# A change to a kernel

A Trainium2 kernel in Tile for eight cores. Each change is traced through the code before it is run; then its result is given, and at the end why.

## The inputs

From the reference program:

~~~python
kernel_name = 'mk_early_fusion_d1_tok_img1024_r4_6f1664'
~~~

The reference program's inputs, by name, type and shape, before any split over the cores:

~~~text
x: bfloat16 [16, 512, 256, 4]
txt: bfloat16 [16, 128, 256]
L0_tok_weight: bfloat16 [256, 4]
L0_tok_weighted_sum: bfloat16 [256, 256]
L0_attn_Wq: bfloat16 [256, 256]
L0_attn_bq: bfloat16 [256]
L0_attn_Wk: bfloat16 [256, 256]
L0_attn_bk: bfloat16 [256]
L0_attn_Wv: bfloat16 [256, 256]
L0_attn_bv: bfloat16 [256]
L0_attn_Wo: bfloat16 [256, 256]
L0_attn_bo: bfloat16 [256]
L0_ffn_sim_matrix: bfloat16 [256, 16]
L0_ffn_gates: bfloat16 [16]
L0_ffn_q_proj: bfloat16 [16, 256, 128]
L0_ffn_k_proj: bfloat16 [16, 256, 128]
L0_ffn_v_proj: bfloat16 [16, 256, 128]
L0_ffn_o_proj: bfloat16 [16, 128, 256]
~~~

## The kernel

This version passes the check below. Lines that stand in the diff are not repeated here, as marked.

~~~python
import numpy as np
from concourse import bass, mybir
from concourse.libnrt import PhysicalAddress, get_dma_mask_from_physical, logical_to_physical_core_id
from concourse.masks import make_identity
ACT = mybir.ActivationFunctionType
OP = mybir.AluOpType
AX = mybir.AxisListType
F32 = mybir.dt.float32
BF = mybir.dt.bfloat16
CORES = ("core_a", "core_b", "hbm")
NB = 2
NT = 5
P = 128
def input_shard_spec():
    return {"x": (CORES, None, None, None), "txt": (CORES, None, None)}
def kernel(tc, ins, outs):
    nc = tc.nc
    out = outs[0]
    x, txt = ins["x"], ins["txt"]
    recv = nc.dram_tensor("recv", [8 * NB, NT * P, 256], BF)
    wdr = nc.dram_tensor("wdr", [NB * NT, 16 * P], BF)
# ... lines 22 to 28 stand in the diff
            return pp.tile([P, 2, 512], F32, tag="s", name="s")
        def acc():
            return pp.tile([P, 512], F32, tag="acc", name="acc", bufs=1)
        def mbank():
            return pp.tile([P, 512], F32, tag="m", name="m", bufs=2)
        def tbank(shape, dt=BF):
            return pp.tile(shape, dt, tag="t", name="t", bufs=1)
        xs = {(b, t): two_k(f"x{b}{t}") for b in range(NB) for t in range(4)}
        txts = cp.tile([P, NB, 256], BF, name="txts")
        stage = four_k("stage")
        ws_n = stage[:, 0:512].rearrange("p (h i) -> p h i", h=2)
        wbc = stage[:, 512:1536]
        wnat = four_k("wnat")
        wn = {n: wnat[:, 512 * i:512 * i + 512].rearrange("p (h i) -> p h i", h=2) for i, n in enumerate("qkvo")}
        def load_x(b, t):
            nc.sync.dma_start(out=xs[b, t][:], in_=x[b, t * P:(t + 1) * P, :, :].rearrange("p i d -> p (i d)"))
        def load_w(n):
            nc.scalar.dma_start(out=wn[n], in_=ins[f"L0_attn_W{n}"][:, :].rearrange("(h p) i -> p h i", p=P))
        ident = cp.tile([P, P], BF, name="ident")
        make_identity(nc, ident[:])
        nc.sync.dma_start(out=ws_n, in_=ins["L0_tok_weighted_sum"][:, :].rearrange("(h p) i -> p h i", p=P))
        nc.scalar.dma_start(out=wbc, in_=ins["L0_tok_weight"][:, :].rearrange("o d -> (o d)").partition_broadcast(P))
        load_x(0, 0)
        load_w("o")
        load_x(0, 1)
        bv = cp.tile([P, 2], BF, name="bv")
        nc.scalar.dma_start(out=bv[:], in_=ins["L0_attn_bv"][:].rearrange("(h p) -> p h", p=P))
        bo = cp.tile([P, 256], BF, name="bo")
        nc.scalar.dma_start(out=bo[:], in_=ins["L0_attn_bo"][:].partition_broadcast(P))
        load_x(0, 2)
        nc.scalar.dma_start(out=txts[:], in_=txt[:, :, :].rearrange("b p c -> p b c"))
        load_x(0, 3)
        for n in "qkv":
            load_w(n)
        brow = wp.tile([P, 8, P], BF, name="brow", tag="xw", bufs=5)[0:1, :, :].rearrange("p a c -> p (a c)").rearrange("p (n h d) -> p n h d", n=2, d=32)
        nc.vector.memset(brow[:, 0, :, :], 0.0)
        nc.vector.memset(brow[:, 1, :, :], 1.0)
        for n in range(2):
            nc.sync.dma_start(out=brow[:, n, :, 0:16], in_=ins["L0_attn_b" + "qk"[n]][:].rearrange("(o h d) -> o h d", o=1, d=16))
        for t in range(4):
            load_x(1, t)
        sim = cp.tile([P, 2, 16], BF, name="sim")
        nc.sync.dma_start(out=sim[:], in_=ins["L0_ffn_sim_matrix"][:, :].rearrange("(p h) e -> p h e", p=P))
        gt = cp.tile([P, 16], BF, name="gt")
        nc.sync.dma_start(out=gt[:], in_=ins["L0_ffn_gates"][:].partition_broadcast(P))
        wq, wk, wv = (cp.tile([P, 16, 2, 128], BF, name=f"moe_{n}") for n in "qkv")
        wo = cp.tile([P, 16, 256], BF, name="moe_o")
        for n, w in (("q", wq), ("k", wk), ("v", wv)):
            nc.sync.dma_start(out=w[:], in_=ins[f"L0_ffn_{n}_proj"][:, :, :].rearrange("e (p h) c -> p e h c", p=P))
        nc.sync.dma_start(out=wo[:], in_=ins["L0_ffn_o_proj"][:, :, :].rearrange("e h c -> h e c"))
        onesf = cp.tile([P, P], F32, name="onesf")
        nc.vector.memset(onesf[:], 1.0)
        mj = cp.tile([P, 4], F32, name="mj")
        nc.vector.memset(mj[:], 0.0)
        for j in range(4):
            nc.vector.memset(mj[32 * j:32 * j + 32, j:j + 1], 1.0)
        mhalf = cp.tile([P, 16], F32, name="mhalf")
        nc.gpsimd.memset(mhalf[:], -0.5)
# ... lines 87 to 96 stand in the diff
                for oh in range(2):
                    nc.tensor.transpose(ps[:, ch, oh, :], src[:, oh, ch * P:(ch + 1) * P], ident[:])
            eng(dst_view, ps)
        wc = four_k("wc")[:].rearrange("p (a d o) -> p a d o", a=2, d=4)
        wsT = cp.tile([P, 2, 256], BF, name="wsT")
        transposed(ws_n, wsT, lambda d, ps: nc.vector.tensor_copy(d[:], ps[:].rearrange("p a b c -> p a (b c)")))
        wbv = wbc.rearrange("p (o d) -> p d o", d=4)
        for ih in range(2):
            for d in range(4):
# ... lines 106 to 112 stand in the diff
        b2 = cp.tile([P, 256], F32, name="b2")
        simf = cp.tile([P, 2, 16], F32, name="simf")
        sn = cp.tile([P, 2, 16], BF, name="sn")
        snn = cp.tile([P, 16], F32, name="snn")
        sig = cp.tile([P, 16], F32, name="sig")
        hb = cp.tile([P, NB, NT, 256], F32, name="hb")
        xn1T = cp.tile([P, NB, 2, NT * P], BF, name="xn1T")
# ... lines 120 to 139 stand in the diff
            nc.vector.tensor_scalar(va[:, 0:1], mv[:, 1:2], 1e-5, None, op0=OP.add)
            if norm:
                nc.vector.tensor_scalar(va[:, 1:2], mv[:, 1:2], 256.0, 1e-36, op0=OP.mult, op1=OP.max)
# ... lines 143 to 155 stand in the diff
            n = 1
            for d in rhs.shape[1:]:
                n *= d
            nc.tensor.matmul(out_, lhsT=lhsT, rhs=rhs, start=start, stop=stop)
            now[0] += max(n, 64) / 1950.0 + 0.003
        def tp(out_, in_):
            nc.tensor.transpose(out_, in_, ident[:])
            now[0] += P / 1950.0 + 0.003
        def take(tag):
            free[tag].sort()
            return free[tag].pop(0)
        def give(tag, after=0.0, n=1):
            free[tag] += [now[0] + after] * n
        def on_act(cost):
            act[0] = max(act[0], now[0] + 0.25) + cost
            return act[0] - now[0]
        def on_dve(cost, start=0.2):
            dve[0] = max(dve[0], now[0] + start) + cost
            return dve[0] - now[0] + 0.1
        def ready_at(w):
            t = 0.0
            for item in w:
                if isinstance(item, float):
                    t = max(t, item)
                elif isinstance(item, tuple) or item == "prep":
                    if item not in done:
                        return None
                    t = max(t, done[item])
                else:
                    if not free[item]:
                        return None
                    t = max(t, min(free[item]))
            return t
        def run(procs):
            procs = [[g, ()] for g in procs]
            while procs:
                best, first = None, None
                for p in procs:
                    t = ready_at(p[1])
                    if t is None:
                        continue
                    if t <= now[0]:
                        best = p
                        break
                    if first is None or t < first:
                        first = t
                if best is None:
                    assert first is not None, [p[1] for p in procs]
                    now[0] = first
                    continue
                try:
                    best[1] = tuple(next(best[0]))
                except StopIteration:
                    procs.remove(best)
        def after(us):
            return now[0] + us
        def prep():
            for n, dst in (("o", woT), ("q", wqkT[0]), ("k", wqkT[1]), ("v", wvT)):
                yield ["m"]
                take("m")
                ps = mbank()[:].bitcast(BF)[:, 0:512].rearrange("p (a b c) -> p a b c", a=2, b=2)
                for ch in range(2):
                    for oh in range(2):
                        tp(ps[:, ch, oh, :], wn[n][:, oh, ch * P:(ch + 1) * P])
                for ch in range(2):
                    if n in "qk":
                        nc.scalar.copy(dst[:, ch, :, 0:16], ps[:, ch, :, :].rearrange("p a (h d) -> p (a h) d", d=16))
                    else:
                        nc.scalar.copy(dst[:, ch, :], ps[:, ch, :, :].rearrange("p a c -> p (a c)"))
                give("m", on_act(0.5))
                if n == "o":
                    yield ["acc", act[0] + 0.1]
                    take("acc")
                    ps = acc()
                    for ch in range(2):
                        mm(ps[:, 0:256], bv[:, ch:ch + 1].to_broadcast([P, P]), woT[:, ch, :], ch == 0, ch == 1)
                    nc.vector.tensor_add(b2[:], ps[:, 0:256], bo[:])
                    done[("b2",)] = now[0]
                    give("acc", on_dve(0.35))
                    yield ["acc"]
                    take("acc")
                    ps = acc()
                    for n in range(2):
                        for g in range(4):
                            mm(ps[:, 4 * n + g:4 * n + g + 1], brow[0:1, n, 4 * g:4 * g + 4, :].rearrange("p a c -> p (a c)"),
                               brow[0:1, 1, 0, 31:32], True, True)
                    nc.vector.tensor_copy(bqkf[:].rearrange("p a b -> p (a b)"), ps[:, 0:8])
                    give("acc", on_dve(0.1))
            done["prep"] = after(on_act(0.0))
        def prep_router():
            nc.vector.tensor_mul(simf[:], sim[:], sim[:])
            yield ["acc"]
            take("acc")
            ps = acc()
            for ch in range(2):
                mm(ps[:, 0:16], onesf[:], simf[:, ch, :], ch == 0, ch == 1)
            nc.vector.tensor_scalar(snn[:], ps[:, 0:16], 1e-24, None, op0=OP.max)
            give("acc", on_dve(0.1))
            nc.gpsimd.tensor_tensor(snn[:], snn[:], mhalf[:], op=OP.pow)
            nc.vector.tensor_mul(sn[:], sim[:], snn[:].unsqueeze(1).to_broadcast([P, 2, 16]))
            nc.scalar.activation(sig[:], gt[:], ACT.Tanh, scale=0.5)
            nc.vector.tensor_scalar(sig[:], sig[:], 0.5, 0.5, op0=OP.mult, op1=OP.add)
            done[("router",)] = after(4.0)
        def tok(b, t):
            if t < 4:
                tag = "t" if b else "s"
                yield [tag]
                take(tag)
                pt = tbank([P, 8, P])[:] if b else pp.tile([P, 2048], BF, tag="s", name="sx")[:, 0:1024].rearrange("p (a c) -> p a c", a=8)
                xv = xs[b, t][:].rearrange("p (h i d) -> p h d i", h=2, d=4)
                for ih in range(2):
                    for d in range(4):
                        tp(pt[:, ih * 4 + d, :], xv[:, ih, d, :])
                xT = wp.tile([P, 8, P], BF, name="xT", tag="xw", bufs=5)
                nc.scalar.copy(xT[:, 0:4, :], pt[:, 0:4, :])
                nc.vector.tensor_copy(xT[:, 4:8, :], pt[:, 4:8, :])
                lat = max(on_act(0.5), on_dve(0.35))
                give(tag, lat)
                give("pT")
                yield ["m", after(lat), ("b2",)]
                take("m")
                ph = mbank()
                for k in range(8):
                    mm(ph[:, 0:256], xT[:, k, :], wc[:, k // 4, k % 4, :], k == 0, k == 7)
                h = ph[:, 0:256]
            else:
                yield [("b2",)]
                h = txts[:, b, :]
            xn = wp.tile([P, 256], BF, name="xn1", bufs=4)
            norm_tile(h, xn[:])
            on_dve(0.5)
            dve[0] += 0.5
            lat = on_dve(0.5) + 0.4
            nc.vector.tensor_add(hb[:, b, t, :], h, b2[:])
            if t < 4:
                give("m", on_dve(0.35))
            yield ["t", after(lat)]
            take("t")
            pt = tbank([P, 2, P])
            for ch in range(2):
                tp(pt[:, ch, :], xn[:, ch * P:(ch + 1) * P])
            nc.scalar.copy(xn1T[:, b, :, t * P:(t + 1) * P], pt[:])
            lat = on_act(0.3)
            give("t", lat)
            done["tok", b, t] = after(lat)
            if b == 1 and all(("tok", b, i) in done for i in range(NT)):
                give("wb")
        def qkv(b):
            yield ["prep"] + [("tok", b, t) for t in range(NT)]
            for n in range(2):
                for g in range(4):
                    yield ["s"]
                    take("s")
                    ps = bank2()
                    pf = ps[:].rearrange("p a c -> p (a c)")
                    for lo, hi in ((0, 512), (512, 640)):
                        for ch in range(2):
# ... lines 313 to 322 stand in the diff
                ps = mbank()
                for ch in range(2):
# ... lines 325 to 400 stand in the diff
            for h in range(16):
                for kt in range(t + 1):
                    mm(pv[:, h, :], pT[b, t, h // 8, kt][:, h // 4 % 2, h % 4, :], v[:, b, kt, h, :], kt == 0, kt == t)
# ... lines 404 to 413 stand in the diff
            yield [after(lat), "t"]
            take("t")
# ... lines 416 to 422 stand in the diff
            yield [after(lat), "acc"]
            take("acc")
# ... lines 425 to 434 stand in the diff
            pt = tbank([P, 2, P])
# ... lines 436 to 442 stand in the diff
            yield [after(lat), "acc", ("router",)]
            take("acc")
# ... lines 445 to 476 stand in the diff
            take("t")
# ... lines 478 to 492 stand in the diff
                xT = xT2[b, t]
# ... lines 494 to 501 stand in the diff
                    ps = mbank()
                    for i in range(32):
                        if i % 8 == 0 and i:
                            yield []
                        a, m = wt[:, i // 2, i % 2, :], xw[i // 8][:, i // 2 % 4, i % 2, :]
                        if n == 2:
                            a, m = m, a
                        mm(ps[:, 0:P], a, m, i == 0, i == 31)
# ... lines 510 to 516 stand in the diff
            take("s")
            ps = bank2()
            pf = ps[:].rearrange("p a c -> p (a c)")
            for lo, hi in ((0, 512), (512, 640)):
                mm(pf[:, lo:hi], fq[:, b, t * P:(t + 1) * P], fk[:, b, lo:hi], True, True)
            m = wp.tile([P, 1], F32, name="fm")
            nc.vector.tensor_reduce(m[:], pf[:, 0:640], axis=AX.X, op=OP.max)
            nc.vector.tensor_scalar(m[:], m[:], -sc, None, op0=OP.mult)
            pr = wp.tile([P, 640], BF, name="pr")
            rsum = wp.tile([P, 1], F32, name="rsum", bufs=4)
            nc.scalar.activation(pr[:], pf[:, 0:640], ACT.Exp, scale=sc, bias=m[:], accum_out=rsum[:])
            nc.vector.reciprocal(rsum[:], rsum[:])
            lat = on_dve(0.8) + 0.9
            give("s", lat)
            yield [after(lat + 0.1), "t"]
            take("t")
            pt = tbank([P, NT, P])
            for kt in range(NT):
                tp(pt[:, kt, :], pr[:, kt * P:(kt + 1) * P])
            fpT = wp.tile([P, NT, P], BF, name="fpT")
            nc.scalar.copy(fpT[:], pt[:])
            give("t", 1.1)
            yield [after(1.2), "acc"]
            take("acc")
            po = acc()
            for kt in range(NT):
                mm(po[:, 0:P], fv[:, b, kt, :], fpT[:, kt, :], kt == 0, kt == NT - 1)
# ... lines 544 to 562 stand in the diff
        def routes(arm, r):
            base = arm.logical - arm.logical % 8
            dst = logical_to_physical_core_id(base, arm.node_id_4)
            mask = get_dma_mask_from_physical(logical_to_physical_core_id(base + r, arm.node_id_4), dst)
            return [i for i in range(16) if mask >> i & 1][:4], PhysicalAddress.from_phys(dst, node_id=arm.node_id_4)
        def send(c, s, b, t0, t1):
            for arm in tc.SwitchCoreId([mybir.EngineType.Pool], n=128):
                r = arm.logical % 8
                if r:
                    eng, pa = routes(arm, r)
                    c.remote_dma(recv[r * NB + b, t0 * P:t1 * P, :].rearrange("(t p) c -> p t c", p=P),
                                 outs_sb[:, b, t0:t1, :], remote_sem=c.sems[s], pid=pa.pnc, routing_id=pa.rid,
                                 dma_engine_mask=sum(1 << i for i in eng))
                elif s == 0:
                    c.wait_entry_barrier(synchronizes=[recv[:, :, :]])
        def collect(c, pieces):
            for arm in tc.SwitchCoreId([mybir.EngineType.Pool, mybir.EngineType.SP], n=128):
                for s, b, t0, t1 in pieces if arm.logical % 8 == 0 else ():
                    c.wait_inc(c.sems[s], sum(len(routes(arm, r)[0]) for r in range(1, 8)), acquire=[recv[:, :, :]])
                    tok = slice(t0 * P, t1 * P)
                    nc.sync.dma_start(out=out[:, :, :].rearrange("(r b) t c -> r b t c", b=NB)[1:8, b, tok, :],
                                      in_=recv[:, :, :].rearrange("(r b) t c -> r b t c", b=NB)[1:8, b, tok, :])
        def sends(c, s_, b, t0, t1):
            yield [("out", b, t) for t in range(t0, t1)]
            send(c, s_, b, t0, t1)
            done["sent", s_] = after(6.0)
        def collects(c, pieces):
            yield [("sent", p[0]) for p in pieces]
            collect(c, pieces)
        with tc.collective(replica_groups=[list(range(8))], sems=5, shared_outs=[recv[:, :, :]]) as c:
            with tc.manual_schedule(engines={mybir.EngineType.PE}):
# ... lines 594 to 600 stand in the diff
            collect(c, [(t, 1, 0 if t == 1 else t, t + 1) for t in range(1, NT)])
~~~

## The check

Each version is built for the chip and then run in the instruction-level simulator with its race detector on. The run must end, and the outputs must be finite and agree with the reference within bounds. A version can fail by a data race, a semaphore race, a deadlock, NaN or inf, wrong values, a read of memory that it has not written, or a refusal by the build. The simulator fills memory that was never written with NaN and refuses most reads of bytes that still belong to an earlier tile. Tile gives a tile its slot at its first write; tiles of one tag take their slots in the order in which the code first writes them, while other ready work may be reordered; a deadlock over slots is found when the kernel is built.

## Change 1, to the kernel above

~~~diff
--- before.py
+++ after.py
@@ -22,7 +22,7 @@
     with tc.sbuf_pool(name="const", bufs=1) as cp, tc.sbuf_pool(name="work", bufs=2) as wp, \
             tc.psum_pool(name="ps", bufs=2) as pp:
         def two_k(name):
-            return wp.tile([P, 1024], BF, name=name, tag="pT", bufs=16)
+            return wp.tile([P, 1024], BF, name=name, tag="pT", bufs=13)
         def four_k(name):
             return wp.tile([P, 2048], BF, name=name, tag="wb", bufs=7)
         def bank2():
@@ -87,10 +87,10 @@
         io16 = cp.tile([P, 16], F32, name="io16")
         nc.gpsimd.iota(io16[:], pattern=[[1, 16]], base=0, channel_multiplier=0, allow_small_or_imprecise_dtypes=True)
         warm = pp.tile([P, 512], F32, tag="acc", name="warm", bufs=1)
-        wsrc = cp.tile([P, 512], BF, name="wsrc")
-        nc.vector.memset(wsrc[:], 0.0)
+        wsrc = two_k("wsrc")
+        nc.vector.memset(wsrc[:, 0:512], 0.0)
         for _ in range(16):
-            nc.tensor.matmul(warm[:], lhsT=wsrc[:, 0:P], rhs=wsrc[:], start=True, stop=True)
+            nc.tensor.matmul(warm[:], lhsT=wsrc[:, 0:P], rhs=wsrc[:, 0:512], start=True, stop=True)
         def transposed(src, dst_view, eng):
             ps = tbank([P, 2, 2, P])
             for ch in range(2):
@@ -106,7 +106,7 @@
                 nc.vector.tensor_mul(wc[:, ih, d, :], wsT[:, ih, :], wbv[:, d, :])
         wqkT = [cp.tile([P, 2, 16, 32], BF, name=f"w{n}T") for n in "qk"]
         for w in wqkT:
-            nc.gpsimd.memset(w[:], 0.0)
+            nc.vector.memset(w[:, :, :, 16:32], 0.0)
         wvT = cp.tile([P, 2, 256], BF, name="wvT")
         woT = cp.tile([P, 2, 256], BF, name="woT")
         bqkf = cp.tile([P, 2, 4], F32, name="bqkf")
@@ -120,20 +120,26 @@
         qkT = cp.tile([P, NB, 2, 4, NT * P], BF, name="qkT")
         qT, kT = (qkT[:, :, n, :, :] for n in range(2))
         v = cp.tile([P, NB, NT, 16, 17], BF, name="v")
-        nc.gpsimd.memset(v[:], 1.0)
+        nc.gpsimd.memset(v[:, :, :, :, 16:17], 1.0)
         neg = cp.tile([P, P], F32, name="neg")
         nc.gpsimd.memset(neg[:], 0.0)
         nc.gpsimd.affine_select(out=neg[:], in_=neg[:], compare_op=OP.is_ge, fill=-1e30, base=0, pattern=[[-1, P]], channel_multiplier=1)
-        ab = cp.tile([P, 2, NB, 4], F32, name="ab")
+        h2 = cp.tile([P, NB, NT, 256], F32, name="h2")
+        sums = cp.tile([P, NB, NT, 16], F32, name="sums")
         fq = cp.tile([P, NB, NT * P], BF, name="fq")
         fk = cp.tile([P, NB, NT * P], BF, name="fk")
         fv = cp.tile([P, NB, NT, P], BF, name="fv")
         outs_sb = cp.tile([P, NB, NT, 256], BF, name="outs_sb")
+        redoing = [False]
+        def wt_(shape, dt, name, bufs=2):
+            if redoing[0]:
+                return wp.tile(shape, dt, name=name + "_r", bufs=1)
+            return wp.tile(shape, dt, name=name, bufs=bufs)
         def norm_tile(src, dst, norm=False):
-            st = wp.tile([P, 6], F32, name="st", bufs=4)
-            mv = wp.tile([P, 2], F32, name="mv", bufs=4)
-            va = wp.tile([P, 2], F32, name="va", bufs=4)
-            rs = wp.tile([P, 2], F32, name="rs", bufs=4)
+            st = wt_([P, 6], F32, name="st", bufs=4)
+            mv = wt_([P, 2], F32, name="mv", bufs=4)
+            va = wt_([P, 2], F32, name="va", bufs=4)
+            rs = wt_([P, 2], F32, name="rs", bufs=4)
             nc.vector.bn_stats(st[:], src)
             nc.vector.bn_aggr(mv[:], st[:])
             n = 1 + norm
@@ -143,13 +149,13 @@
             nc.gpsimd.tensor_tensor(rs[:, 0:n], va[:, 0:n], mhalf[:, 0:n], op=OP.pow)
             nc.vector.tensor_scalar(dst, src, mv[:, 0:1], rs[:, 0:1], op0=OP.subtract, op1=OP.mult)
             if norm:
-                rn = wp.tile([P, 1], F32, name="rn", bufs=4)
+                rn = wt_([P, 1], F32, name="rn", bufs=4)
                 nc.vector.tensor_scalar(rn[:], rs[:, 1:2], va[:, 0:1], rs[:, 0:1], op0=OP.mult, op1=OP.mult)
                 nc.vector.tensor_scalar(rn[:], rn[:], 1e12, None, op0=OP.min)
                 return rn
         now = [0.0]
         done = {}
-        free = {"s": [0.0, 0.0], "acc": [0.0], "t": [0.0], "m": [0.0, 0.0], "pT": [0.0] * 8, "wb": [0.0] * 4}
+        free = {"s": [0.0, 0.0], "acc": [0.0], "t": [0.0], "m": [0.0, 0.0], "pT": [0.0] * 5, "wb": [0.0] * 4}
         act = [0.0]
         dve = [0.0]
         def mm(out_, lhsT, rhs, start, stop):
@@ -313,10 +319,8 @@
                             mm(pf[:, lo:hi], wqkT[n][:, ch, 4 * g:4 * g + 4, :].rearrange("p a c -> p (a c)"), xn1T[:, b, ch, lo:hi], ch == 0, ch == 1)
                     dst = (qT, kT)[n][:, b, g, :]
                     nc.scalar.activation(dst, pf[:, 0:640], ACT.Identity, bias=bqkf[:, n, g:g + 1])
-                    nc.vector.tensor_reduce(ab[:, n, b, g:g + 1], dst, axis=AX.X, op=OP.max, apply_absolute_value=True)
                     lat = on_act(0.7)
                     give("s", lat)
-                    on_dve(0.75, lat)
             for t in range(NT):
                 yield ["m"]
                 take("m")
@@ -325,76 +329,93 @@
                     mm(ps[:, 0:256], xn1T[:, b, ch, t * P:(t + 1) * P], wvT[:, ch, :], ch == 0, ch == 1)
                 nc.vector.tensor_copy(v[:, b, t, :, 0:16], ps[:, 0:256].rearrange("p (h d) -> p h d", d=16))
                 give("m", on_dve(0.35))
-            nc.vector.tensor_mul(ab[:, 0, b, :], ab[:, 0, b, :], ab[:, 1, b, :])
-            hd = wp.tile([P, 4, 4], F32, name="hd")
-            nc.vector.tensor_mul(hd[:], ab[:, 0, b, :].unsqueeze(2).to_broadcast([P, 4, 4]), mj[:].unsqueeze(1).to_broadcast([P, 4, 4]))
-            yield [after(on_dve(0.2)), "acc"]
+            done["q", b] = after(0.8)
+        def true_max(b):
+            for qt in range(NT):
+                nk = (qt + 1) * P
+                mx = wp.tile([P, 4, 4, 32], BF, name="mx", bufs=1)
+                nc.vector.memset(mx[:], 0.0)
+                for h in range(16):
+                    g, j = h // 4, h % 4
+                    qh = wp.tile([P, P], BF, name="qh")
+                    nc.vector.tensor_scalar(qh[:], qT[:, b, g, qt * P:nk], mj[:, j:j + 1], None, op0=OP.mult)
+                    ps = bank2()
+                    pf = ps[:].rearrange("p a c -> p (a c)")
+                    for lo, hi in ((0, min(nk, 512)), (512, nk)):
+                        if lo < hi:
+                            nc.tensor.matmul(pf[:, lo:hi], lhsT=qh[:], rhs=kT[:, b, g, lo:hi], start=True, stop=True)
+                    nc.vector.tensor_add(pf[:, nk - P:nk], pf[:, nk - P:nk], neg[:])
+                    nc.vector.tensor_reduce(mx[:, g, j, 16:17], pf[:, 0:nk], axis=AX.X, op=OP.max, negate=True)
+                pt = tbank([P, 4, P])
+                for g in range(4):
+                    nc.tensor.transpose(pt[:, g, :], mx[:, g, :, :].rearrange("p a c -> p (a c)"), ident[:])
+                nc.vector.tensor_add(qT[:, b, :, qt * P:nk], qT[:, b, :, qt * P:nk], pt[:])
+        def checked(b):
+            yield [("sum", b, t) for t in range(NT)] + ["acc"]
             take("acc")
             ps = acc()
-            mm(ps[:, 0:16], onesf[:], hd[:].rearrange("p a b -> p (a b)"), True, True)
-            bd = wp.tile([P, 1], F32, name="bd")
-            nc.vector.tensor_reduce(bd[:], ps[:, 0:16], axis=AX.X, op=OP.max)
+            mn = wp.tile([P, 2], F32, name="mn")
+            ok = wp.tile([P, 1], F32, name="ok")
+            sm = sums[:, b, :, :].rearrange("p t h -> p (t h)")
+            nc.vector.tensor_reduce(mn[:, 0:1], sm, axis=AX.X, op=OP.max)
+            nc.vector.tensor_reduce(mn[:, 1:2], sm, axis=AX.X, op=OP.min)
+            nc.vector.tensor_scalar(ok[:], mn[:, 0:1], 1e30, None, op0=OP.is_lt)
+            nc.vector.scalar_tensor_tensor(ok[:], in0=mn[:, 1:2], scalar=1e-30, in1=ok[:], op0=OP.is_gt, op1=OP.mult)
+            mm(ps[:, 0:1], onesf[:], ok[:], True, True)
             fl = wp.tile([P, 1], mybir.dt.int32, name="fl")
-            nc.vector.tensor_scalar(fl[:], bd[:], 300.0, None, op0=OP.is_le)
-            lat = on_dve(0.2)
-            give("acc", lat)
-            yield [after(lat + 0.3)]
-            fix(b, fl)
-            done["q", b] = after(0.3)
-        def fix(b, fl):
-            safe = nc.values_load(fl[0:1, 0:1], engines=[mybir.EngineType.PE, mybir.EngineType.DVE], min_val=0, max_val=1)
+            nc.vector.tensor_scalar(fl[:], ps[:, 0:1], P - 0.5, None, op0=OP.is_gt)
+            give("acc", 2.0)
+            yield [after(2.0), ("proj", b), "acc"]
+            safe = nc.values_load(fl[0:1, 0:1], min_val=0, max_val=1)
             with tc.If(safe < 1):
-                for qt in range(NT):
-                    nk = (qt + 1) * P
-                    mx = wp.tile([P, 4, 4, 32], BF, name="mx", bufs=1)
-                    nc.vector.memset(mx[:], 0.0)
-                    for h in range(16):
-                        g, j = h // 4, h % 4
-                        qh = wp.tile([P, P], BF, name="qh")
-                        nc.vector.tensor_scalar(qh[:], qT[:, b, g, qt * P:nk], mj[:, j:j + 1], None, op0=OP.mult)
-                        ps = bank2()
-                        pf = ps[:].rearrange("p a c -> p (a c)")
-                        for lo, hi in ((0, min(nk, 512)), (512, nk)):
-                            if lo < hi:
-                                nc.tensor.matmul(pf[:, lo:hi], lhsT=qh[:], rhs=kT[:, b, g, lo:hi], start=True, stop=True)
-                        nc.vector.tensor_add(pf[:, nk - P:nk], pf[:, nk - P:nk], neg[:])
-                        nc.vector.tensor_reduce(mx[:, g, j, 16:17], pf[:, 0:nk], axis=AX.X, op=OP.max, negate=True)
-                    pt = tbank([P, 4, P])
-                    for g in range(4):
-                        nc.tensor.transpose(pt[:, g, :], mx[:, g, :, :].rearrange("p a c -> p (a c)"), ident[:])
-                    nc.vector.tensor_add(qT[:, b, :, qt * P:nk], qT[:, b, :, qt * P:nk], pt[:])
+                keep = now[0], act[0], dve[0], dict(free), dict(done)
+                now[0] = act[0] = dve[0] = 0.0
+                free.update({"s": [0.0, 0.0], "acc": [0.0], "t": [0.0], "m": [0.0, 0.0], "pT": [0.0] * 5, "wb": [0.0] * NT})
+                for k in [k for k in done if len(k) > 2 and k[1] == b and k[0] in ("exp", "w", "sum")]:
+                    del done[k]
+                redoing[0] = True
+                true_max(b)
+                run([scores(b)] + [chain(b, t) for t in range(NT)] + [moe(b)])
+                redoing[0] = False
+                now[0], act[0], dve[0], old, olddone = keep
+                free.update(old)
+                done.clear()
+                done.update(olddone)
+            done["moe", b] = after(0.3)
         pT = {}
         def scores(b):
             yield [("q", b)]
             for qt in range(NT):
-                qz = wp.tile([P, 4, 4, P], BF, name="qz", bufs=3)
+                qz = wp.tile([P, 4, 4, P], BF, name="qz", bufs=2)
                 for j in range(4):
-                    eng = nc.vector
-                    eng.tensor_scalar(qz[:, :, j, :], qT[:, b, :, qt * P:(qt + 1) * P], mj[:, j:j + 1], None, op0=OP.mult)
-                lat = on_dve(0.85)
+                    nc.vector.tensor_scalar(qz[:, :, j, :], qT[:, b, :, qt * P:(qt + 1) * P], mj[:, j:j + 1], None, op0=OP.mult)
+                lat = on_dve(1.1)
                 if qt == 0:
                     yield [after(lat)]
-                for kt in reversed(range(qt + 1)):
-                    for gp in range(2):
-                        yield ["s", "pT"]
-                        take("s")
-                        take("pT")
-                        ps = bank2()
-                        for gg in range(2):
-                            g = 2 * gp + gg
-                            mm(ps[:, gg, :], kT[:, b, g, kt * P:(kt + 1) * P], qz[:, g, :, :].rearrange("p j q -> p (j q)"), True, True)
-                        dst = two_k("pT")[:]
-                        pT[b, qt, gp, kt] = dst.rearrange("p (g j q) -> p g j q", g=2, j=4)
-                        nc.scalar.activation(dst, ps[:].rearrange("p a c -> p (a c)"), ACT.Exp, scale=0.25)
-                        if kt == qt:
-                            nc.gpsimd.affine_select(out=dst, in_=dst, compare_op=OP.is_ge, fill=0.0, base=0,
-                                                    pattern=[[0, 8], [1, P]], channel_multiplier=-1)
-                        give("s", on_act(0.91) + 0.1)
-                done["exp", b, qt] = act[0] + (1.3 if qt == 0 else 0.2)
+                units = [(kt, gp) for kt in reversed(range(qt + 1)) for gp in range(2)]
+                if redoing[0]:
+                    units.sort(key=lambda u: u[1])
+                for kt, gp in units:
+                    yield ["s", "pT"]
+                    take("s")
+                    take("pT")
+                    ps = bank2()
+                    for gg in range(2):
+                        g = 2 * gp + gg
+                        mm(ps[:, gg, :], kT[:, b, g, kt * P:(kt + 1) * P], qz[:, g, :, :].rearrange("p j q -> p (j q)"), True, True)
+                    dst = (wp.tile([P, 1024], BF, name="pTr", tag="xw", bufs=5) if redoing[0] else two_k("pT"))[:]
+                    pT[b, qt, gp, kt] = dst.rearrange("p (g j q) -> p g j q", g=2, j=4)
+                    nc.scalar.activation(dst, ps[:].rearrange("p a c -> p (a c)"), ACT.Exp, scale=0.25)
+                    if kt == qt:
+                        nc.gpsimd.affine_select(out=dst, in_=dst, compare_op=OP.is_ge, fill=0.0, base=0,
+                                                pattern=[[0, 8], [1, P]], channel_multiplier=-1)
+                    give("s", on_act(0.91) + 0.1)
+                    if kt == (qt if redoing[0] and qt == 0 else 0):
+                        done["exp", b, qt, gp] = act[0] + (1.3 if qt == 0 else 0.2)
         wb = {}
         xT2 = {}
         def chain(b, t):
-            yield [("exp", b, t), "acc"]
+            yield [("exp", b, t, 0), "acc"]
             take("acc")
             po = acc()
             pv = po[:, 0:272].rearrange("p (h d) -> p h d", d=17)
@@ -404,10 +425,12 @@
                 if h % 8 == 7:
                     give("pT", 0.1, t + 1)
                 if h % 4 == 3 and h < 15:
-                    yield []
-            rc = wp.tile([P, 16, 1], F32, name="rc")
+                    yield [("exp", b, t, 1)] if h == 7 else []
+            rc = wt_([P, 16, 1], F32, name="rc")
             nc.vector.reciprocal(rc[:], pv[:, :, 16:17])
-            at = wp.tile([P, 256], BF, name="at")
+            nc.vector.tensor_copy(sums[:, b, t, :].unsqueeze(2), pv[:, :, 16:17])
+            done["sum", b, t] = after(0.8)
+            at = wt_([P, 256], BF, name="at")
             nc.vector.tensor_mul(at[:].rearrange("p (h d) -> p h d", d=16), pv[:, :, 0:16], rc[:].to_broadcast([P, 16, 16]))
             lat = on_dve(0.5)
             give("acc", lat)
@@ -416,7 +439,7 @@
             pt = tbank([P, 2, P])
             for ch in range(2):
                 tp(pt[:, ch, :], at[:, ch * P:(ch + 1) * P])
-            aT = wp.tile([P, 2, P], BF, name="aT")
+            aT = wt_([P, 2, P], BF, name="aT")
             nc.vector.tensor_copy(aT[:], pt[:])
             lat = on_dve(0.2)
             give("t", lat)
@@ -425,10 +448,10 @@
             ph = acc()
             for ch in range(2):
                 mm(ph[:, 0:256], aT[:, ch, :], woT[:, ch, :], ch == 0, ch == 1)
-            nc.vector.tensor_add(hb[:, b, t, :], ph[:, 0:256], hb[:, b, t, :])
+            nc.vector.tensor_add(h2[:, b, t, :], ph[:, 0:256], hb[:, b, t, :])
             give("acc", on_dve(0.35))
-            xn = wp.tile([P, 256], BF, name="xn2")
-            n2 = norm_tile(hb[:, b, t, :], xn[:], norm=True)
+            xn = wt_([P, 256], BF, name="xn2")
+            n2 = norm_tile(h2[:, b, t, :], xn[:], norm=True)
             on_dve(0.6)
             yield [after(on_dve(0.6, 2.0)), "t"]
             take("t")
@@ -436,7 +459,7 @@
             xv = xn[:].rearrange("p (c h) -> p h c", h=2)
             for ch in range(2):
                 tp(pt[:, ch, :], xv[:, ch, :])
-            xT = xT2[b, t] = wp.tile([P, 2, P], BF, name="xn2T", bufs=10)
+            xT = xT2[b, t] = xT2[b, t] if redoing[0] else wp.tile([P, 2, P], BF, name="xn2T", bufs=10)
             nc.vector.tensor_copy(xT[:], pt[:])
             lat = on_dve(0.2)
             give("t", lat)
@@ -445,32 +468,32 @@
             pl = acc()
             for ch in range(2):
                 mm(pl[:, 0:16], xT[:, ch, :], sn[:, ch, :], ch == 0, ch == 1)
-            lg = wp.tile([P, 16], F32, name="lg")
+            lg = wt_([P, 16], F32, name="lg")
             nc.vector.scalar_tensor_tensor(lg[:], in0=pl[:, 0:16], scalar=n2[:], in1=sig[:], op0=OP.mult, op1=OP.subtract)
             give("acc", on_dve(0.15))
-            m8 = wp.tile([P, 8], F32, name="m8")
-            i8 = wp.tile([P, 8], mybir.dt.uint32, name="i8")
+            m8 = wt_([P, 8], F32, name="m8")
+            i8 = wt_([P, 8], mybir.dt.uint32, name="i8")
             nc.vector.max_with_indices(m8[:], i8[:], lg[:])
-            ie = wp.tile([P, 2], F32, name="ie")
+            ie = wt_([P, 2], F32, name="ie")
             nc.vector.tensor_copy(ie[:], i8[:, 0:2])
-            fb = wp.tile([P, 16], F32, name="fb")
-            f2 = wp.tile([P, 16], F32, name="f2")
+            fb = wt_([P, 16], F32, name="fb")
+            f2 = wt_([P, 16], F32, name="f2")
             nc.vector.tensor_scalar(f2[:], io16[:], ie[:, 1:2], None, op0=OP.is_equal)
             nc.vector.scalar_tensor_tensor(fb[:], in0=io16[:], scalar=ie[:, 0:1], in1=f2[:], op0=OP.is_equal, op1=OP.add)
-            ia = wp.tile([P, 1], F32, name="ia")
+            ia = wt_([P, 1], F32, name="ia")
             nc.vector.tensor_scalar(ia[:], m8[:, 0:1], 0.0, None, op0=OP.is_le)
-            mk = wp.tile([P, 16], F32, name="mk")
+            mk = wt_([P, 16], F32, name="mk")
             nc.vector.tensor_scalar(mk[:], lg[:], 0.0, None, op0=OP.is_gt)
             nc.vector.scalar_tensor_tensor(mk[:], in0=fb[:], scalar=ia[:], in1=mk[:], op0=OP.mult, op1=OP.add)
-            gm = wp.tile([P, 1], F32, name="gm")
+            gm = wt_([P, 1], F32, name="gm")
             nc.vector.tensor_scalar(gm[:], m8[:, 0:1], 0.0, -1.0, op0=OP.max, op1=OP.mult)
             nc.vector.tensor_scalar(lg[:], lg[:], 0.0, None, op0=OP.max)
             nc.scalar.activation(lg[:], lg[:], ACT.Exp, bias=gm[:])
-            ws = wp.tile([P, 1], F32, name="ws")
-            we = wp.tile([P, 16], F32, name="we")
+            ws = wt_([P, 1], F32, name="ws")
+            we = wt_([P, 16], F32, name="we")
             nc.vector.scalar_tensor_tensor(we[:], in0=lg[:], scalar=1.0, in1=mk[:], op0=OP.mult, op1=OP.mult, accum_out=ws[:])
             nc.vector.reciprocal(ws[:], ws[:])
-            wbf = wp.tile([P, 16], BF, name="wbf")
+            wbf = wt_([P, 16], BF, name="wbf", bufs=10)
             nc.vector.tensor_scalar(wbf[:], we[:], ws[:], None, op0=OP.mult)
             on_dve(1.0)
             yield [after(on_dve(0.3, 2.8) + 0.3), "t", "wb"]
@@ -478,15 +501,17 @@
             take("wb")
             pw = tbank([16, P])
             tp(pw[:], wbf[:])
-            wt = wp.tile([16, P], BF, name="wt")
+            wt = wt_([16, P], BF, name="wt")
             nc.vector.tensor_copy(wt[:], pw[:])
             give("t", on_dve(0.15))
             i = b * NT + t
             nc.sync.dma_start(out=wdr[i, :].rearrange("(e t) -> e t", e=16), in_=wt[:])
-            w = wb[b, t] = four_k("wb")[:].rearrange("p (e t) -> p e t", e=16)
+            w = wb[b, t] = wb[b, t] if redoing[0] else four_k("wb")[:].rearrange("p (e t) -> p e t", e=16)
             nc.sync.dma_start(out=w.rearrange("p e t -> p (e t)"), in_=wdr[i, :].partition_broadcast(P))
             done["w", b, t] = after(8.5)
         def moe(b):
+            if b and not redoing[0]:
+                yield [("moe", 0)]
             for t in range(NT):
                 yield [("w", b, t)]
                 w = wb[b, t]
@@ -494,8 +519,8 @@
                 xw = []
                 for i in range(4):
                     xw.append(wp.tile([P, 4, 2, P], BF, name="xw", bufs=5))
-                    nc.vector.tensor_mul(xw[i][:], xT[:].unsqueeze(1).to_broadcast([P, 4, 2, P]), w[:, 4 * i:4 * i + 4, :].unsqueeze(2).to_broadcast([P, 4, 2, P]))
-                yield [after(on_dve(2.4))]
+                    (nc.gpsimd if i == 3 else nc.vector).tensor_mul(xw[i][:], xT[:].unsqueeze(1).to_broadcast([P, 4, 2, P]), w[:, 4 * i:4 * i + 4, :].unsqueeze(2).to_broadcast([P, 4, 2, P]))
+                yield [after(on_dve(1.8))]
                 for n, wt in enumerate((wq, wk, wv)):
                     yield ["m"]
                     take("m")
@@ -510,7 +535,7 @@
                     dst = fv[:, b, t, :] if n == 2 else (fq, fk)[n][:, b, t * P:(t + 1) * P]
                     nc.scalar.copy(dst, ps[:, 0:P])
                     give("m", 0.6)
-            done["moe", b] = after(0.6)
+            done["proj", b] = after(0.6)
         sc = float(1.0 / np.sqrt(128.0))
         def ffn(b, t):
             yield [("moe", b), "s"]
@@ -544,19 +569,20 @@
             oT = wp.tile([P, P], BF, name="oT")
             nc.scalar.copy(oT[:], po[:, 0:P])
             give("acc", 0.6)
-            ow = wp.tile([P, 16, P], BF, name="ow", bufs=2)
+            ow = []
             for i in range(2):
-                (nc.gpsimd if i else nc.vector).tensor_mul(ow[:, 8 * i:8 * i + 8, :], oT[:].unsqueeze(1).to_broadcast([P, 8, P]), wb[b, t][:, 8 * i:8 * i + 8, :])
+                ow.append(wp.tile([P, 8, P], BF, name="ow", bufs=3))
+                (nc.gpsimd if i else nc.vector).tensor_mul(ow[i][:], oT[:].unsqueeze(1).to_broadcast([P, 8, P]), wb[b, t][:, 8 * i:8 * i + 8, :])
             give("wb", 2.0)
             on_dve(0.6, 0.6)
             yield [after(2.0), "m"]
             take("m")
             pe = mbank()
             for e in range(16):
-                mm(pe[:, 0:256], ow[:, e, :], wo[:, e, :], e == 0, e == 15)
+                mm(pe[:, 0:256], ow[e // 8][:, e % 8, :], wo[:, e, :], e == 0, e == 15)
                 if e % 4 == 3 and e < 15:
                     yield []
-            nc.vector.scalar_tensor_tensor(outs_sb[:, b, t, :], in0=pe[:, 0:256], scalar=rsum[:], in1=hb[:, b, t, :], op0=OP.mult, op1=OP.add)
+            nc.vector.scalar_tensor_tensor(outs_sb[:, b, t, :], in0=pe[:, 0:256], scalar=rsum[:], in1=h2[:, b, t, :], op0=OP.mult, op1=OP.add)
             give("m", 0.8)
             nc.sync.dma_start(out=out[b, t * P:(t + 1) * P, :], in_=outs_sb[:, b, t, :])
             done["out", b, t] = now[0]
@@ -594,7 +620,7 @@
                 procs = [tok(0, t) for t in (0, 1, 2, 3, 4)] + [prep(), qkv(0), scores(0)]
                 procs += [tok(1, t) for t in range(NT)] + [qkv(1), prep_router(), scores(1)]
                 procs += [chain(b, t) for b in range(NB) for t in range(NT)]
-                procs += [moe(0)] + [ffn(0, t) for t in range(NT)] + [sends(c, 0, 0, 0, NT), moe(1), collects(c, [(0, 0, 0, NT)])]
+                procs += [checked(0), moe(0)] + [ffn(0, t) for t in range(NT)] + [sends(c, 0, 0, 0, NT), checked(1), moe(1), collects(c, [(0, 0, 0, NT)])]
                 procs += [ffn(1, t) for t in range(NT)]
                 procs += [sends(c, t, 1, 0 if t == 1 else t, t + 1) for t in range(1, NT)]
                 run(procs)
~~~

### Trace

1. The hunks, in order.
   - `two_k`, tag `pT`: 16 to 13 slots of 2 KiB.
   - `wsrc` moves from the constant pool to `two_k`; memset and matmuls use columns 0:512.
   - `wqkT`: only columns 16:32 zeroed, on VectorE. `v`: only column 16 set to 1.
   - `ab` goes; `h2` and `sums` arrive; `wt_` gives one-slot `_r` tags while `redoing[0]`. `free["pT"]` goes from 8 to 5.
   - `qkv` loses the bound and `fix`; `true_max` and `checked` replace them, with a second `scores`/`chain`/`moe` inside `tc.If`.
   - `scores`: `qz` 3 to 2 slots, units sorted in the redo, and redo tiles `pTr` under `tag="xw", bufs=5`.
   - `chain`: per-`gp` waits, `sums`, `h2`, `wbf` with 10 slots, `xT2` and `wb` reused in the redo.
   - `moe`: waits for `("moe", 0)`, GpSimd writes `xw[3]`, sets `proj`. `ffn`: `ow` split into two tiles, reads `h2`. `procs` gains `checked`.

2. Slots of `pT`. The eight `xs` loads and the `wsrc` memset take 9 of 13, leaving 4. `wsrc` is read last by the 16 warm matmuls, so a fifth comes free: `[0.0] * 5`. Each `tok` adds one by `give("pT")`: 5 + 8 = 13. The count agrees.

3. Are all bytes of `wqkT` and `v` still written? `prep` copies into `dst[:, ch, :, 0:16]`, the memset covers 16:32. `qkv` writes `v[:, b, t, :, 0:16]`, the memset column 16. Both close.

4. `h2` is written by `tensor_add(h2[:, b, t, :], ph..., hb...)` before `norm_tile` and `ffn` read it. `hb` now survives, so a redo can add again. `sums` is written per chain, and `checked` waits on `("sum", b, t)`. GpSimd's `xw[3]` and `ow[1]` operands are all SBUF, as the Trainium skill's PSUM page demands of that engine.

5. Which outer tiles are alive when the If of `checked(0)` is traced? A chain in mid-PV holds the only `acc`, but the yield `[after(2.0), ("proj", b), "acc"]` requires it free. `moe(0)` has ended and `moe(1)` waits for `("moe", 0)`, so no outer `xw` of `moe` is open. `scores(1)` has likely ended by then, so no outer `qz` is open across the If. This closes.

6. Bookkeeping. `dict(free)` keeps the old lists, and `free.update` installs new ones, so `+=` does not reach the saved ones. `done` loses `exp`, `w`, `sum` of `b` and is restored later. `("q", b)` keeps its time, so `scores` first jumps `now` to it; call that 0 below.

7. Redo PV alone: are 5 `xw` slots enough? For qt = 4 the sorted units are five of gp 0, then five of gp 1. After `kt == 0` of gp 0, `exp(b, 4, 0)` is set, `chain` does heads 0 to 7 and gives 5 back. That fits `free["pT"] = 5` exactly, if nothing else uses the tag.

8. Something else does: `xw.append(wp.tile([P, 4, 2, P], BF, name="xw", bufs=5))` in `moe(b)`, which is in the same `run([scores(b)] + ... + [moe(b)])`. It takes four slots of that tag, and its only yield before them is `[("w", b, t)]`; no credit is taken for them. Can `moe` allocate while `pTr` tiles are open?

9. Timing as the generator computes it, assuming `("router",)` is already past; it needs one early `acc`.
   - qt = 0: start at 1.4, two units, `exp` gp 0 at 4.39; chain 0 ends PV near 5.8, its aT step at 6.6, `ph` at 9.8, `xn` transpose at 13.4, logits near 16.8.
   - Its yield `on_dve(0.3, 2.8) + 0.3` gives 20.3, and `done["w", b, 0] = after(8.5)` gives about 28.8.
   - `scores` has 30 units. ACT at 0.91 each is 27.3 with no stall, after 1.4: about 28.7 at the very earliest. But five credits and one `acc` stall it.

10. The stalls by hand. At 17.48 the first gp 1 unit of qt = 3 takes the last credit. Chain 3 needs `acc`, which chains 1 and 2 hold until 22.2; it returns 4 credits at 23.46. The other three gp 1 units run to about 25.78, then the unit (4, gp 0) of qt = 4 at 26.16 uses the last credit. `exp(3, 1)` is 27.17; chain 3 finishes at 28.32 and returns 4 credits at 28.4. Units (3, gp 0) and (2, gp 0) run back to back to 29.48. The next `s` is free near 30.2. `("w", b, 0)` at 28.8 is met, so `moe` runs before unit (1, gp 0).

11. State then. Open `pTr` tiles: kt = 4, 3, 2 of qt = 4, gp 0, three slots. All earlier ones have their readers already traced. `moe` writes `xw[0]` to `xw[3]`: 3 + 4 = 7 tiles against 5 slots. `xw[0]` and `xw[1]` get slots, `xw[2]` must wait for a release.
   - The three `pTr` tiles are released by heads 0 to 7 of `chain(b, 4)`, whose inner loop `for kt in range(t + 1)` starts each head with kt = 0. The kt = 0 and kt = 1 tiles are first written after `xw[3]`, and tiles of one tag are first written in code order.
   - `xw[0]` is released by the projections, and even the first, `for i in range(32)` with `xw[i // 8]`, needs `xw[2]` and `xw[3]`; the second and third read `xw[0]` again after it.
   So `xw[2]` waits for the kt = 4 tile, that for PV, PV for the kt = 0 tile, and that for `xw[2]`. The cycle closes.

12. Does a shift in these times rescue it? Two open `pTr` tiles of an incomplete set already suffice (2 + 4 > 5). If `moe` comes first, its four `xw` leave one slot; score units placed between its projections fill both `s` slots with exps waiting for an `xw` slot, and the PE stream, kept in written order by `manual_schedule`, would stall before the projections that release it. Safety would need no overlap, and `moe` for tiles 0 to 3 becomes ready one by one with no link to `scores`. The branch need not be taken: slots are allocated for its body when the kernel is built.

13. Remaining places. The one-slot `_r` tags: `at_r` of chain t + 1 waits for the transpose of chain t, which stands earlier on PE; no cycle from that order. `wbf` with 10 slots covers the ten chains that may wait for `wb`. `ow` with 3 slots is written and read in order by `ffn`. No fault there.

14. Weighing. Races, unwritten reads and wrong values found no support. The fault met first is the shared `xw` tag between the redo's `pTr` and `moe`'s `xw`, a slot cycle that the build would meet before any run. The residual doubt is the hand timing. The forecast is a deadlock over slots, found at build.

Verdict before the run: it deadlocks (chance of passing: 9 in 100).

### Result

The version deadlocked.

~~~text
concourse.bass_interp.DeadlockException: Deadlock detected!
Tile xw_3875 (needed by I-3876, InstTensorTensor from kernel.py::522) is waiting for a slot of tag 'xw' (without tag= or offset=, a tile's tag is its name) of pool 'work' (bufs=5); all of that tag's slots are held by pTr_3786, pTr_3829, pTr_3834, xw_3871, xw_3873.
If the tiles on a line above must be live at the same time, raise bufs= for their tag or give some of them another tag.
Core 0, ins I-3878, InstTensorTensor from kernel.py::522 deadlocked waiting for instruction I-3876, InstTensorTensor from kernel.py::522 to start in instruction I-3878
Core 0, ins I-3913, InstActivation from kernel.py::408 deadlocked waiting for instruction I-3878, InstTensorTensor from kernel.py::522 to start in instruction I-3913
Core 0, ins I-3918, InstActivation from kernel.py::408 deadlocked waiting for instruction I-3913, InstActivation from kernel.py::408 to start in instruction I-3918
Core 0, ins I-3960, InstMatmult from kernel.py::165 deadlocked waiting for instruction I-3876, InstTensorTensor from kernel.py::522 to complete in instruction I-3960
Core 0, ins I-3961, InstMatmult from kernel.py::165 deadlocked waiting for instruction I-3876, InstTensorTensor from kernel.py::522 to complete in instruction I-3961
Core 0, ins I-3961, InstMatmult from kernel.py::165 deadlocked waiting for instruction I-3960, InstMatmult from kernel.py::165 to start in instruction I-3961
Core 0, ins I-3962, InstMatmult from kernel.py::165 deadlocked waiting for instruction I-3961, InstMatmult from kernel.py::165 to start in instruction I-3962
Core 0, ins I-3963, InstMatmult from kernel.py::165 deadlocked waiting f
~~~

## Trying a fix

Steps 8 to 11 found this: pTr_3786, pTr_3829, pTr_3834, xw_3871 and xw_3873 fill the five slots, and xw_3875 is step 11's `xw[2]`. The repair must keep `moe(b)` from opening its four tiles until every redo `pTr` has its readers written; space then stays unchanged.

~~~diff
--- before.py
+++ after.py
@@ -376,5 +376,6 @@
                 redoing[0] = True
                 true_max(b)
-                run([scores(b)] + [chain(b, t) for t in range(NT)] + [moe(b)])
+                run([scores(b)] + [chain(b, t) for t in range(NT)])
+                run([moe(b)])
                 redoing[0] = False
                 now[0], act[0], dve[0], old, olddone = keep
~~~

The first `run` returns only after all chains have written their PV readers, so at most five `pTr` tiles are open and none remains when `moe(b)` starts. Its four `xw` fit five slots, and all `("w", b, t)` are set. No space is added, and the outer schedule is restored as before. The remaining risk is a second slot cycle, among the one-slot `_r` tags or in the redo for b = 1, which the first deadlock hid. Chance of passing: 77 in 100.

The patched version passed the check.

The run confirms that with `run([moe(b)])` after the first `run` the whole kernel builds and passes, with no second slot cycle; the patched version was not run on a chip. Nothing printed shows whether the run took the branch `safe < 1`, so the pass bears out that the redo's body can be built, not the values it would compute. The patch cures the fault for the check. It gives up the overlap, inside the redo only, of `moe` with `scores` and the chains. More slots for tag `xw`, or a tag of its own for `pTr`, would be another place, at a cost in space; neither was run.

## Why change 1 failed

The rule that decides the case is the check's own: tiles of one tag are first written in code order, so a tile that gets no slot also holds back every later tile of its tag, even those whose readers would free slots. `free["pT"]`, set to five in the redo, counts only the `pTr` tiles, while `moe(b)` in the same `run` took four more without credit. Before the change, `scores` took `two_k` tiles of tag `pT`, and `moe` had `xw` apart from them.

On a chip. The build stops while the instructions are being ordered, so no program exists and nothing reaches a chip.

The trace in hindsight. The forecast was right. Steps 8 and 11 decided it. Step 9 assumed `("router",)` past, a guess, and the clock times there and in step 10 are not confirmed one by one.

Step 2, "Each `tok` adds one": only `t < 4` does, eight of ten, though its total of 13 stands. Step 12, "Safety would need no overlap", is too strong: one open `pTr` tile plus four is five, which fits at that instant. The other ordering that step 12 describes, with `moe` first, was not run.

To carry over. When a change puts new tiles under a tag that another generator in the same `run` also uses, add up the slots both can hold at once, and check that the credit list counts both users, or that one user has ended before the other starts.
